# A change to a kernel

A Trainium2 kernel in Tile for eight cores. Each change is traced through the code before it is run; then its result is given, and at the end why.

## The inputs

From the reference program:

~~~python
kernel_name = 'mk_seq_postln_d1_jaxref_r4_87d275'
~~~

The reference program's inputs, by name, type and shape, before any split over the cores:

~~~text
L0_attn_u: bfloat16 [2, 2048, 512]
L0_attn_W_in: bfloat16 [2184, 512]
L0_attn_conv_w: bfloat16 [1152, 4]
L0_attn_conv_b: bfloat16 [1152]
L0_attn_dt_bias: bfloat16 [8]
L0_attn_A_log: bfloat16 [8]
L0_attn_D: bfloat16 [8]
L0_attn_norm_w: bfloat16 [1024]
L0_attn_W_out: bfloat16 [512, 1024]
L0_ffn_W_up: bfloat16 [2048, 512]
L0_ffn_W_gate: bfloat16 [2048, 512]
L0_ffn_W_down: bfloat16 [512, 2048]
~~~

## The kernel

This version passes the check below.

~~~python
import numpy as np
import ml_dtypes
import concourse.bass as bass
import concourse.tile as tile
from concourse import mybir
from concourse.libnrt import PhysicalAddress, get_dma_mask_from_physical, logical_to_physical_core_id
BF = mybir.dt.bfloat16
F32 = mybir.dt.float32
ACT = mybir.ActivationFunctionType
ALU = mybir.AluOpType
GROUPS = [list(range(8))]
ALL8 = ("core_a", "core_b", "hbm")
def input_shard_spec():
    return {
        "L0_attn_u": ("core_a", None, None),
        "L0_attn_W_out": (None, ALL8),
        "L0_attn_norm_w": (ALL8,),
        "L0_ffn_W_up": (ALL8, None),
        "L0_ffn_W_gate": (ALL8, None),
        "L0_ffn_W_down": (None, ALL8),
    }
def _tables():
    i = np.arange(128)
    ident = np.eye(128)
    tri_gt = (i[:, None] > i[None, :]) * 1.0
    tri_le = (i[:, None] <= i[None, :]) * 1.0
    ones = np.ones((128, 128))
    sd = (i[:, None] % 64 == i[None, :] % 64) * 1.0
    sel = np.zeros((128, 128))
    for g in range(4):
        sel[32 * g + 2 * g, 0:64] = 1.0
        sel[32 * g + 2 * g + 1, 64:128] = 1.0
    cst = np.concatenate([ident, tri_gt, tri_le, ones, sd, sel], axis=1)
    per = np.zeros((8, 128, 32), np.float32)
    for r in range(8):
        per[r, :, 0] = 1.0 if r % 4 else 0.0
        for j in range(3):
            m = 1.0 if j < r % 4 else 0.0
            per[r, :, 4 + 4 * j:8 + 4 * j] = m
            per[r, :, 16 + 4 * j:20 + 4 * j] = 1.0 - m
    return cst.astype(ml_dtypes.bfloat16), per
NWARM = 9
def kernel(tc, ins, outs):
    with tc.manual_schedule():
        _kernel(tc, ins, outs)
def _kernel(tc, ins, outs):
    nc = tc.nc
    out = outs[0]
    u_d = ins["L0_attn_u"]
    win = ins["L0_attn_W_in"]
    cst_np, per_np = _tables()
    cst_d = nc.inline_tensor(cst_np, name="cst_tab")
    per_d = nc.inline_tensor(per_np, name="per_tab")
    u2 = u_d.rearrange("b l d -> (b l) d")
    from contextlib import ExitStack
    with ExitStack() as es:
        cp = es.enter_context(tc.tile_pool(name="cp", bufs=1))
        wk = es.enter_context(tc.tile_pool(name="wk", bufs=2))
        pp = es.enter_context(tc.tile_pool(name="pp", bufs=6, space=bass.MemoryType.PSUM))
        ps = es.enter_context(tc.tile_pool(name="ps", bufs=2, space=bass.MemoryType.PSUM))
        def big(shape=(128, 512), dt=F32, name="pbig"):
            return pp.tile(list(shape), dt, tag="big", name=name)
        def small(shape, dt=F32, name="psml"):
            return ps.tile(list(shape), dt, tag="sml", name=name)
        def ct(shape, dt, name, tag=None):
            return cp.tile(list(shape), dt, name=name, tag=tag or name)
        un = ct([128, 4, 512], BF, "un")
        hun = ct([4, 512], BF, "hun")
        uT = ct([128, 4, 512], BF, "uT")
        uTh = ct([128, 4, 4], BF, "uTh")
        wTb = ct([128, 4, 144], BF, "wTb")
        wTx = ct([128, 4, 1024], BF, "wTx", "t_wTx")
        wTz = ct([128, 4, 1024], BF, "wTz", "t_wTz")
        pid_a = nc.scalar.partition_id()
        q_a = nc.scalar.snap((pid_a & 3) * 512)
        h_a = nc.scalar.snap(((pid_a + 3) & 3) * 512 + 508)
        nc.sync.dma_start_transpose(wTb[:], win[2040:2184, :])
        for q in range(4):
            nc.sync.dma_start_transpose(wTx[:, :, q * 256:(q + 1) * 256], win[1024 + q * 256:1280 + q * 256, :])
        wug = ct([128, 2, 4, 256], BF, "wug")
        wds = ct([128, 2, 512], BF, "wds")
        wos = ct([128, 512], BF, "wos")
        nc.sync.dma_start_transpose(wug[:, 0, :, :], ins["L0_ffn_W_up"][:, :])
        nc.sync.dma_start_transpose(wug[:, 1, :, :], ins["L0_ffn_W_gate"][:, :])
        nc.sync.dma_start_transpose(wds[:], ins["L0_ffn_W_down"][:, :])
        for q in range(4):
            nc.sync.dma_start_transpose(wTz[:, :, q * 256:(q + 1) * 256], win[q * 256:256 + q * 256, :])
        nc.sync.dma_start_transpose(wos[:, None, :], ins["L0_attn_W_out"][:, :])
        nc.scalar.dma_start(out=un[:], in_=u2[bass.ds(q_a, 512), :].rearrange("(a p) d -> p a d", p=128))
        nc.scalar.dma_start(out=hun[:], in_=u2[bass.ds(h_a, 4), :])
        cst = ct([128, 6, 128], BF, "cst")
        nc.gpsimd.dma_start(out=cst[:], in_=cst_d[:, :].rearrange("p (a b) -> p a b", a=6))
        ident, tri_gt, tri_le, ones = cst[:, 0, :], cst[:, 1, :], cst[:, 2, :], cst[:, 3, :]
        sd, sel = cst[:, 4, :], cst[:, 5, :]
        rows = ct([128, 24], BF, "rows")
        nc.gpsimd.dma_start(out=rows[:, 8:16], in_=ins["L0_attn_A_log"][None, :].to_broadcast([128, 8]))
        nc.gpsimd.dma_start(out=rows[:, 0:8], in_=ins["L0_attn_dt_bias"][None, :].to_broadcast([128, 8]))
        nc.gpsimd.dma_start(out=rows[:, 16:24], in_=ins["L0_attn_D"][None, :].to_broadcast([128, 8]))
        cw = ct([128, 18, 4], BF, "cw")
        for half in range(2):
            nc.gpsimd.dma_start(
                out=cw[half * 64:half * 64 + 64, :, :], in_=ins["L0_attn_conv_w"].rearrange("(q p) k -> p q k", p=64))
        pid_g = nc.gpsimd.partition_id()
        per = ct([128, 32], F32, "per")
        nc.gpsimd.dma_start(out=per[:], in_=per_d[bass.ds(pid_g, 1), :, :].rearrange("o p f -> (o p) f"))
        cb_row = ct([97, 1152], BF, "cb_row")
        for o in range(0, 128, 32):
            nc.gpsimd.dma_start(out=cb_row[o:o + 1, :], in_=ins["L0_attn_conv_b"][None, :])
        cb_bc = ct([128, 2], BF, "cb_bc")
        cbv = ins["L0_attn_conv_b"]
        for half in range(2):
            nc.gpsimd.dma_start(
                out=cb_bc[half * 64:half * 64 + 64, :], in_=cbv[1024:1152].rearrange("(w p) -> p w", w=2))
        nw = ct([128, 1], BF, "nw")
        nc.gpsimd.dma_start(out=nw[:], in_=ins["L0_attn_norm_w"][:, None])
        pid_t = nc.tensor.partition_id()
        b_t = nc.tensor.snap(pid_t & 4)
        wrm = ct([128, 512], BF, "wrm", "Gm")
        nc.vector.memset(wrm[:], 0.0)
        onesf = ct([128, 128], F32, "onesf")
        nc.vector.memset(onesf[:], 1.0)
        pwm = big(name="pwm")
        for _ in range(NWARM):
            nc.tensor.matmul(pwm[:], wrm[:, 0:128], wrm[:], start=True, stop=True)
        pid_v = nc.vector.partition_id()
        b_v = nc.vector.snap(pid_v & 4)
        rf = ct([128, 24], F32, "rf")
        negA = ct([128, 8], F32, "negA")
        cwf = ct([128, 18, 2], F32, "cwf")
        tgf = ct([128, 128], F32, "tgf")
        nc.scalar.activation(negA[:], rows[:, 8:16], ACT.Exp)
        nc.vector.tensor_copy(rf[:], rows[:])
        nc.vector.tensor_copy(tgf[:], tri_gt)
        scr = ct([128, 8], F32, "scr")
        nc.scalar.activation(scr[:], negA[:], ACT.Softplus)
        def keep_warm(n):
            for _ in range(n):
                nc.tensor.matmul(pwm[:], wrm[:, 0:128], wrm[:], start=True, stop=True)
        for c in range(4):
            pt = big([128, 4, 128], BF, "ptu")
            for k in range(4):
                nc.tensor.transpose(pt[:, k, :], un[:, c, k * 128:(k + 1) * 128], ident)
            if c % 2:
                nc.scalar.copy(uT[:, :, c * 128:(c + 1) * 128], pt[:])
            else:
                nc.vector.tensor_copy(uT[:, :, c * 128:(c + 1) * 128], pt[:])
        pth = small([128, 4, 4], BF, name="pth")
        for k in range(4):
            nc.tensor.transpose(pth[:, k, :], hun[:, k * 128:(k + 1) * 128], ident[0:4, 0:4])
        nc.vector.tensor_copy(uTh[:], pth[:])
        nc.vector.tensor_copy(cwf[0:64], cw[0:64, :, 0:4:2])
        nc.vector.tensor_copy(cwf[64:128], cw[64:128, :, 1:4:2])
        keep_warm(2)
        dg = ct([128, 32, 64], BF, "dg")
        dgb = ct([128, 2, 128], BF, "dgb")
        dgc = ct([128, 2, 128], BF, "dgc")
        DI = ct([128, 8, 128], BF, "DI")
        def pool_diag(o, src, w):
            nc.gpsimd.tensor_scalar(o, src, w, 1.0, op0=ALU.mult, op1=ALU.mult)
        for w, dd in enumerate((dgb, dgc)):
            for k in range(2):
                pool_diag(dd[:, k, :], sd, cwf[:, 16 + w, k:k + 1])
        cwx = cwf[:].rearrange("p q k -> p (q k)")
        for i in range(4):
            sl = slice(i * 8, i * 8 + 8)
            nc.gpsimd.tensor_tensor(
                dg[:, sl, :], sd[:, None, 0:64].to_broadcast([128, 8, 64]), cwx[:, sl, None].to_broadcast([128, 8, 64]), ALU.mult)
        mhalf = ct([128, 4], F32, "mhalf")
        nc.gpsimd.memset(mhalf[:], -0.5)
        xT = ct([128, 9, 2, 516], BF, "xT", "t_xT")
        dAp = ct([128, 4, 4, 32], BF, "dAp")
        nc.vector.memset(dAp[:], 0.0)
        ps_dt = small([128, 4, 8], name="ps_dt")
        for c in range(4):
            for k in range(4):
                nc.tensor.matmul(ps_dt[:, c, :], uT[:, k, c * 128:(c + 1) * 128], wTb[:, k, 136:144], start=k == 0, stop=k == 3)
        ps_h = small([128, 9, 4], name="ps_h")
        def win_cols(i):
            return (wTb, 8) if i == 8 else (wTx, i * 128)
        def inproj(i):
            w, o = win_cols(i)
            pm = big(name="pm")
            for k in range(4):
                nc.tensor.matmul(pm[:], w[:, k, o:o + 128], uT[:, k, :], start=k == 0, stop=k == 3)
            return pm
        def halo(i):
            w, o = win_cols(i)
            for k in range(4):
                nc.tensor.matmul(ps_h[:, i, :], w[:, k, o:o + 128], uTh[:, k, :], start=k == 0, stop=k == 3)
        def halo_evac(lo, hi):
            nc.vector.tensor_scalar(xT[0:64, lo:hi, 0, 0:4], ps_h[0:64, lo:hi, :], per[0:64, 0:1], None, op0=ALU.mult)
            nc.vector.tensor_scalar(xT[64:128, lo:hi, 1, 0:3], ps_h[64:128, lo:hi, 1:4], per[64:128, 0:1], None, op0=ALU.mult)
        def evac(i, pm):
            nc.scalar.copy(xT[0:64, i, 0, 4:516], pm[0:64, :])
            nc.vector.tensor_copy(xT[64:128, i, 1, 3:515], pm[64:128, :])
        def stack(lo, hi):
            nc.sync.dma_start(out=xT[64:128, lo:hi, 0, 0:515], in_=xT[0:64, lo:hi, 0, 1:516])
            nc.sync.dma_start(out=xT[0:64, lo:hi, 1, 1:516], in_=xT[64:128, lo:hi, 1, 0:515])
        xdt = ct([128, 4, 8], F32, "xdt")
        nc.vector.tensor_tensor(xdt[:], ps_dt[:], rf[:, None, 0:8].to_broadcast([128, 4, 8]), ALU.add)
        dt = ct([128, 4, 8], F32, "dt")
        nc.scalar.activation(dt[:], xdt[:], ACT.Softplus)
        halo(8)
        pm8 = inproj(8)
        halo_evac(8, 9)
        nc.vector.tensor_copy(xT[64:128, 8, 1, 3:515], pm8[64:128, :])
        nc.vector.tensor_copy(xT[0:64, 8, 0, 4:516], pm8[0:64, :])
        stack(8, 9)
        dA = ct([128, 4, 8], F32, "dA")
        nc.vector.scalar_tensor_tensor(dA[:], dt[:], -1.0, negA[:, None, :].to_broadcast([128, 4, 8]), op0=ALU.mult, op1=ALU.mult)
        nc.vector.tensor_copy(dAp[:, :, :, 0:8], dA[:, :, None, :].to_broadcast([128, 4, 4, 8]))
        pms = [inproj(0), inproj(1)]
        def build_rt(c):
            rt = wk.tile([128, 8, 128], BF, name="rt", tag="rt")
            for h in range(8):
                nc.vector.tensor_scalar(rt[:, h, :], tri_le, dA[:, c, h:h + 1], None, op0=ALU.mult)
            return rt
        rt = build_rt(0)
        ps_w = small([128, 2, 32], name="ps_w")
        nc.tensor.matmul(ps_w[:, 0, :], tgf[:], dA[:].rearrange("p c h -> p (c h)"), start=True, stop=True)
        nc.tensor.matmul(ps_w[:, 1, :], onesf[:], dA[:].rearrange("p c h -> p (c h)"), start=True, stop=True)
        ew = ct([128, 2, 4, 8], F32, "ew")
        nc.scalar.activation(ew[:].rearrange("p a c h -> p (a c h)"), ps_w[:].rearrange("p a c -> p (a c)"), ACT.Exp)
        psE = big([128, 512], name="psE")
        for c in range(4):
            nc.tensor.matmul(
                psE[:, c * 128:(c + 1) * 128], dAp[:, c, :, :].rearrange("p a b -> p (a b)"), tri_le, start=True, stop=True)
        ecT = ct([128, 512], BF, "ecT")
        nc.scalar.activation(ecT[:], psE[:], ACT.Exp)
        for i in (0, 1):
            evac(i, pms[i])
        for i in range(8):
            halo(i)
        halo_evac(0, 8)
        stack(0, 2)
        asum = ct([128, 3], F32, "asum")
        junk = wk.tile([128, 1024], BF, name="junk", tag="junk")
        def abs_sum(i):
            t = wds[:].rearrange("p a b -> p (a b)") if i == 2 else wug[:, i, :, :].rearrange("p a b -> p (a b)")
            nc.scalar.activation(junk[:], t, ACT.Abs, accum_out=asum[:, i:i + 1])
        gate = ct([128, 16], F32, "gate")
        sall = ct([1, 8, 16], F32, "sall")
        wo_all = ct([128, 8, 512], BF, "wo_all")
        wug_all = ct([128, 8, 2, 4, 256], BF, "wug_all")
        Tall = ct([128, 8, 512], BF, "Tall", "t_Tall")
        wd_all = ct([128, 8, 2, 512], BF, "wd_all")
        shared = {
            "s": sall[:],
            "o": wo_all[:],
            "ug": wug_all[:].rearrange("p r a b c -> p r (a b c)"),
            "t": Tall[:],
            "d": wd_all[:].rearrange("p r a b -> p r (a b)"),
        }
        sends = ExitStack()
        cc = None
        def gather(key, src):
            sem = cc.sems[list(shared).index(key)]
            inc = cc.remote_dma_broadcast_einops(shared[key], src, remote_sem=sem, repeat="R p f -> S p R f")
            cc.wait_inc(sem, inc, acquire=[shared[key]])
        srow = ct([1, 16], F32, "srow")
        def exchange():
            nc.vector.tensor_copy(gate[:, 0:4], wTx[:, 0, 0:1024:256])
            nc.vector.tensor_copy(gate[:, 4:8], wTz[:, 0, 0:1024:256])
            nc.vector.tensor_copy(gate[:, 8:9], wTb[:, 0, 0:1])
            nc.vector.tensor_copy(gate[:, 9:11], wug[:, :, 0, 0])
            nc.vector.tensor_copy(gate[:, 11:12], wds[:, 0, 0:1])
            nc.vector.tensor_copy(sall[:, 0, 0:12], gate[0:1, 0:12])
            nc.vector.tensor_copy(srow[:, 3:12], gate[0:1, 0:9])
            ps_s = small([1, 16], name="ps_s")
            nc.tensor.matmul(ps_s[:, 0:3], onesf[:, 0:1], asum[:], start=True, stop=True)
            for c in range(4):
                nc.tensor.matmul(ps_s[:, 8:16], onesf[:, 0:1], dA[:, c, :], start=c == 0, stop=c == 3)
            nc.vector.tensor_copy(srow[:, 0:3], ps_s[:, 0:3])
            nc.scalar.activation(srow[:, 8:16], ps_s[:, 8:16], ACT.Exp)
            nonlocal cc
            cc = sends.enter_context(
                tc.collective(replica_groups=GROUPS, shared_outs=list(shared.values()), sems=len(shared)))
            gather("s", srow[:])
            gather("o", wos[:])
            nc.gpsimd.tensor_tensor(
                DI[:], cst[:, 0:1, :].to_broadcast([128, 8, 128]), rf[:, 16:24, None].to_broadcast([128, 8, 128]), ALU.mult)
        wv = ct([128, 4, 8], BF, "wv")
        dec = ct([128, 4, 4], F32, "dec")
        pd = ct([128, 4, 4], F32, "pd")
        cbf = ct([128, 2], F32, "cbf")
        nwf = ct([128, 1], F32, "nwf")
        def out_weights():
            nc.vector.tensor_copy(nwf[:], nw[:])
            nc.vector.tensor_scalar(wos[:], wos[:], nwf[:], None, op0=ALU.mult)
        def small_decays():
            nc.vector.tensor_copy(cbf[:], cb_bc[:])
            nc.vector.tensor_tensor(wv[:], ew[:, 0, :, :], dt[:], ALU.mult)
            ewp = ew[:].rearrange("p a c (g e) -> p a c g e", e=2)
            nc.vector.tensor_copy(dec[0:64, :, :], ewp[0:64, 1, :, :, 0])
            nc.vector.tensor_copy(dec[64:128, :, :], ewp[64:128, 1, :, :, 1])
            nc.vector.tensor_copy(pd[:, 1, :], dec[:, 0, :])
            for c in range(1, 3):
                nc.vector.tensor_tensor(pd[:, c + 1, :], pd[:, c, :], dec[:, c, :], ALU.mult)
        L = ct([128, 4, 8, 128], BF, "L", "t_L")
        ec = ct([128, 4, 512], BF, "ec")
        for c in range(4):
            pls = []
            for g in range(2):
                pl = big([128, 4, 128], name="pl")
                nc.tensor.matmul(pl[:], tri_gt, rt[:, g * 4:(g + 1) * 4, :], start=True, stop=True)
                pls.append(pl)
            if c == 2:
                out_weights()
                exchange()
            if c < 3:
                rt = build_rt(c + 1)
                for i in (2 + 2 * c, 3 + 2 * c):
                    pm = inproj(i)
                    evac(i, pm)
                stack(2 + 2 * c, 4 + 2 * c)
            for g in range(2):
                nc.scalar.activation(L[:, c, g * 4:(g + 1) * 4, :], pls[g][:], ACT.Exp)
            nc.gpsimd.tensor_tensor(L[:, c, :, :], L[:, c, :, :], dt[:, c, :, None].to_broadcast([128, 8, 128]), ALU.mult)
            if c == 0:
                abs_sum(0)
                abs_sum(1)
            if c == 1:
                abs_sum(2)
                small_decays()
        BT = ct([128, 512], BF, "BT")
        CT = ct([128, 512], BF, "CT")
        for w, (dd, o) in enumerate(((dgb, BT), (dgc, CT))):
            pm = big(name="pm")
            for k in range(2):
                nc.tensor.matmul(pm[:], dd[:, k, :], xT[:, 8, w, 1 + 2 * k:513 + 2 * k], start=k == 0, stop=k == 1)
            nc.scalar.activation(o[:], pm[:], ACT.Silu, bias=cbf[:, w:w + 1])
        ps_sc = small([128, 8, 16], name="ps_sc")
        nc.tensor.matmul(ps_sc[:].rearrange("p r f -> p (r f)"), onesf[0:1, :], sall[:].rearrange("p r f -> p (r f)"), start=True, stop=True)
        sx = ct([128, 8, 16], F32, "sx")
        nc.vector.tensor_copy(sx[:], ps_sc[:])
        sc = ct([128, 3], F32, "sc")
        nc.vector.tensor_reduce(sc[:], sx[:, :, 0:3].rearrange("p r f -> p f r"), axis=mybir.AxisListType.X, op=ALU.add)
        nc.vector.tensor_scalar(sc[:], sc[:], 1.0 / (2048 * 512), 1e-8, op0=ALU.mult, op1=ALU.add)
        isc = ct([128, 3], F32, "isc")
        nc.vector.reciprocal(isc[:], sc[:])
        sgd = ct([128, 1], F32, "sgd")
        nc.vector.tensor_tensor(sgd[:], sc[:, 1:2], sc[:, 2:3], ALU.mult)
        Btok = ct([128, 4, 64], BF, "Btok")
        pm = big([128, 4, 64], name="pm")
        nc.tensor.matmul(pm[:], ones[0:1, :], cb_row[0:1, None, 1024:1088].to_broadcast([1, 4, 64]), start=True, stop=False)
        for c in range(4):
            for k in range(2):
                o = 1 + 2 * k + c * 128
                nc.tensor.matmul(pm[:, c, :], xT[:, 8, 0, o:o + 128], dgb[:, k, 0:64], start=False, stop=(c == 3 and k == 1))
        nc.scalar.activation(Btok[:], pm[:], ACT.Silu)
        c192 = ct([128, 1], F32, "c192")
        nc.vector.memset(c192[:], 192.0)
        def tern(v, w):
            nc.scalar.activation(v, v, ACT.Identity, scale=isc[:, w:w + 1], bias=c192[:])
            nc.vector.tensor_scalar(v, v, 193.0, 191.0, op0=ALU.min, op1=ALU.max)
            nc.vector.tensor_scalar(v, v, 192.0, None, op0=ALU.subtract)
        for w in range(2):
            tern(wug[:, w, :, :].rearrange("p a b -> p (a b)"), w)
        gather("ug", wug[:].rearrange("p a b c -> p (a b c)"))
        for g in range(4):
            pe = big(name="pe")
            nc.tensor.matmul(pe[:], sel[32 * g:32 * g + 32, :], ecT[32 * g:32 * g + 32, :], start=True, stop=True)
            nc.scalar.copy(ec[:, g, :], pe[:])
        Bw = ct([128, 4, 8, 64], BF, "Bw")
        for c in range(4):
            nc.vector.tensor_tensor(
                Bw[:, c, :, :],
                Btok[:, c, None, :].to_broadcast([128, 8, 64]),
                wv[:, c, :, None].to_broadcast([128, 8, 64]),
                ALU.mult)
        xtok = ct([128, 4, 1024], BF, "xtok", "t_xtok")
        cpm = {}
        def conv_bias(cs):
            for n, (c, hf) in enumerate((c, hf) for c in cs for hf in range(2)):
                o = n * 32
                cpm[c, hf] = pm = big(name="pm")
                nc.tensor.matmul(pm[:], ones[o:o + 1, :], cb_row[o:o + 1, hf * 512:(hf + 1) * 512], start=True, stop=False)
        def conv_x(c):
            for hf in range(2):
                pm = cpm[c, hf]
                for q in range(8):
                    for k in range(2):
                        o = 1 + 2 * k + c * 128
                        nc.tensor.matmul(
                            pm[:, q * 64:(q + 1) * 64], xT[:, hf * 4 + q // 2, q % 2, o:o + 128], dg[:, (hf * 8 + q) * 2 + k, :],
                            start=False, stop=(k == 1 and q == 7))
                nc.scalar.activation(xtok[:, c, hf * 512:(hf + 1) * 512], pm[:], ACT.Silu)
        Pl = ct([128, 4, 4, 128], BF, "Pl")
        Tt = ct([128, 512], BF, "Tt")
        def state(c):
            pS = big([128, 4, 128], name="pS")
            for h in range(8):
                o = (h % 2) * 64
                nc.tensor.matmul(pS[o:o + 64, h // 2, :], Bw[:, c, h, :], xtok[:, c, h * 128:(h + 1) * 128], start=True, stop=True)
            dst = Tt[:].rearrange("p (g q) -> p g q", g=4) if c == 3 else Pl[:, c + 1, :, :]
            if c == 0:
                nc.vector.tensor_copy(dst, pS[:])
            else:
                for g in range(4):
                    nc.vector.scalar_tensor_tensor(dst[:, g, :], Pl[:, c, g, :], dec[:, c, g:g + 1], pS[:, g, :], op0=ALU.mult, op1=ALU.add)
        ecd = ct([128, 4, 512], BF, "ecd")
        def make_ec(g):
            nc.vector.tensor_tensor(ec[:, g, :], ec[:, g, :], CT[:], ALU.mult)
        def make_ecd(c):
            for g in range(4):
                nc.scalar.mul(ecd[:, g, c * 128:(c + 1) * 128], ec[:, g, c * 128:(c + 1) * 128], pd[:, c, g:g + 1])
        def make_M(c):
            nc.vector.tensor_tensor(L[:, c, :, :], L[:, c, :, :], Gm[:, c, None, :].to_broadcast([128, 8, 128]), ALU.mult)
            nc.vector.tensor_tensor(L[:, c, :, :], L[:, c, :, :], DI[:], ALU.add)
        conv_bias((0, 1))
        conv_x(0)
        pG = big([128, 4, 128], name="pG")
        for c in range(4):
            nc.tensor.matmul(pG[:, c, :], BT[0:64, c * 128:(c + 1) * 128], CT[0:64, c * 128:(c + 1) * 128], start=True, stop=True)
        Gm = ct([128, 4, 128], BF, "Gm")
        nc.vector.tensor_tensor(Gm[:], pG[:], tri_le[:, None, :].to_broadcast([128, 4, 128]), ALU.mult)
        mm = per[:, 4:16].rearrange("p (j g) -> p j g", j=3)
        om = per[:, 16:28].rearrange("p (j g) -> p j g", j=3)
        gk = ct([128, 3, 4], F32, "gk")
        for e in range(2):
            nc.vector.tensor_tensor(gk[e * 64:e * 64 + 64], sx[e * 64:e * 64 + 64, bass.ds(b_v, 3), 8 + e:16:2], mm[e * 64:e * 64 + 64], ALU.mult)
        nc.vector.tensor_tensor(gk[:], gk[:], om, ALU.add)
        cf = ct([128, 3, 4], F32, "cf")
        nc.vector.tensor_copy(cf[:, 2, :], mm[:, 2, :])
        nc.vector.tensor_tensor(cf[:, 1, :], gk[:, 2, :], mm[:, 1, :], ALU.mult)
        nc.vector.tensor_tensor(cf[:, 0, :], gk[:, 1, :], gk[:, 2, :], ALU.mult)
        nc.vector.tensor_tensor(cf[:, 0, :], cf[:, 0, :], mm[:, 0, :], ALU.mult)
        make_M(0)
        conv_x(1)
        state(0)
        make_M(1)
        dj = ct([128, 3, 4, 128], BF, "dj")
        for j in range(3):
            for g in range(4):
                pool_diag(dj[:, j, g, :], ident, cf[:, j, g:g + 1])
        conv_bias((2,))
        conv_x(2)
        state(1)
        conv_bias((3,))
        conv_x(3)
        state(2)
        zs = ct([128, 8, 512], BF, "zs", "t_zs")
        def zproj(i):
            pm = big(name="pm")
            for k in range(4):
                nc.tensor.matmul(pm[:], wTz[:, k, i * 128:(i + 1) * 128], uT[:, k, :], start=k == 0, stop=k == 3)
            nc.scalar.activation(zs[:, i, :], pm[:], ACT.Silu)
        zproj(0)
        state(3)
        gather("t", Tt[:])
        for c in range(4):
            make_ec(c)
        make_M(2)
        make_M(3)
        zproj(1)
        tern(wds[:].rearrange("p a b -> p (a b)"), 2)
        gather("d", wds[:].rearrange("p a b -> p (a b)"))
        sends.close()
        for i in range(2, 8):
            zproj(i)
            if i % 2:
                make_ecd(i // 2)
        yg = ct([128, 8, 512], BF, "yg", "t_wTx")
        sq = ct([128, 8, 512], BF, "sq", "t_wTz")
        ps_v = small([128, 4], name="ps_v")
        def y_diag(h):
            py = big(name="py")
            for c in range(4):
                s = slice(c * 128, (c + 1) * 128)
                nc.tensor.matmul(py[:, s], xtok[:, c, h * 128:(h + 1) * 128], L[:, c, h, :], start=c == 0, stop=False)
            return py
        def y_loc(g, pair):
            for c in range(1, 4):
                s = slice(c * 128, (c + 1) * 128)
                for e, py in enumerate(pair):
                    o = e * 64
                    nc.tensor.matmul(py[:, s], Pl[o:o + 64, c, g, :], ec[o:o + 64, g, s], start=False, stop=False)
        def y_in(g, pair):
            for e, py in enumerate(pair):
                o = e * 64
                nc.tensor.matmul(py[:, 0:128], PinB[o:o + 64, g, :], ec[o:o + 64, g, 0:128], start=False, stop=False)
            for e, py in enumerate(pair):
                o = e * 64
                nc.tensor.matmul(py[:, 128:512], PinB[o:o + 64, g, :], ecd[o:o + 64, g, 128:512], start=False, stop=True)
            for e, py in enumerate(pair):
                h = 2 * g + e
                nc.vector.tensor_tensor(yg[:, h, :], py[:], zs[:, h, :], ALU.mult)
                nc.scalar.activation(sq[:, h, :], yg[:, h, :], ACT.Square)
        def ssq(h):
            for c in range(4):
                nc.tensor.matmul(
                    ps_v[:, c:c + 1], sq[:, h, c * 128:(c + 1) * 128], ones[:, 0:1], start=(h == 0 and c == 0), stop=(h == 7 and c == 3))
        def pair_of(g):
            pair = [y_diag(2 * g), y_diag(2 * g + 1)]
            y_loc(g, pair)
            return pair
        pairs = [pair_of(g) for g in range(2)]
        pin = big([128, 4, 128], name="pin")
        for g in range(4):
            for j in range(3):
                src = Tall[:, bass.ds(b_t + j, 1), g * 128:(g + 1) * 128].rearrange("p o q -> p (o q)")
                nc.tensor.matmul(pin[:, g, :], dj[:, j, g, :], src, start=(g == 0 and j == 0), stop=(g == 3 and j == 2))
        PinB = ct([128, 4, 128], BF, "PinB")
        nc.scalar.copy(PinB[:], pin[:])
        pair = [y_diag(4)]
        y_in(0, pairs[0])
        y_in(1, pairs[1])
        pair.append(y_diag(5))
        y_loc(2, pair)
        y_in(2, pair)
        ssq(0)
        pair = pair_of(3)
        y_in(3, pair)
        for h in range(1, 4):
            ssq(h)
        def ln_stats(src, between=None):
            st = wk.tile([128, 6], F32, name="st", tag="st")
            nc.vector.bn_stats(st[:], src)
            if between:
                between()
            return ln_rstd(src, st[:])
        def ln_rstd(src, st):
            mv = wk.tile([128, 2], F32, name="mv", tag="mv")
            nc.vector.bn_aggr(mv[:], st)
            rs = wk.tile([128, 1], F32, name="rs", tag="rs")
            nc.vector.tensor_scalar(rs[:], mv[:, 1:2], 1e-5, None, op0=ALU.add)
            nc.gpsimd.tensor_tensor(rs[:], rs[:], mhalf[:, 0:1], ALU.pow)
            return src, mv, rs
        def ln_apply(dst, state):
            src, mv, rs = state
            nc.vector.tensor_scalar(dst, src, mv[:, 0:1], rs[:], op0=ALU.subtract, op1=ALU.mult)
        x1 = ct([128, 4, 512], BF, "x1")
        x1T = ct([128, 4, 512], BF, "x1T", "ec")
        rr = ct([128, 4], F32, "rr")
        lns = []
        def x1_transpose(c):
            ptx = small([128, 4, 128], BF, "ptx")
            for k in range(4):
                nc.tensor.transpose(ptx[:, k, :], x1[:, c, k * 128:(k + 1) * 128], ident)
            nc.scalar.copy(x1T[:, :, c * 128:(c + 1) * 128], ptx[:])
        for c in range(4):
            po = big(name="po")
            for h in range(8):
                if c == 0 and h in (3, 4, 5, 7):
                    ssq({3: 4, 4: 5, 5: 6, 7: 7}[h])
                nc.tensor.matmul(po[:], yg[:, h, c * 128:(c + 1) * 128], wo_all[:, h, :], start=h == 0, stop=h == 7)
            if c == 0:
                nc.vector.tensor_scalar(rr[:], ps_v[:], 1.0 / 1024, 1e-5, op0=ALU.mult, op1=ALU.add)
                for t in range(4):
                    nc.gpsimd.tensor_tensor(rr[:, t:t + 1], rr[:, t:t + 1], mhalf[:, 0:1], ALU.pow)
            hh = wk.tile([128, 512], F32, name="hh", tag="hh")
            nc.vector.scalar_tensor_tensor(hh[:], po[:], rr[:, c:c + 1], un[:, c, :], op0=ALU.mult, op1=ALU.add)
            between = (lambda c=c: ln_apply(x1[:, c - 1, :], lns[c - 1])) if c in (1, 2) else None
            lns.append(ln_stats(hh[:], between))
            if c == 3:
                x1_transpose(0)
        ln_apply(x1[:, 2, :], lns[2])
        ln_apply(x1[:, 3, :], lns[3])
        hT = ct([128, 16, 512], BF, "hT", "t_xT")
        def upgate(et, pu, pg, sl):
            r, a = et // 2, et % 2
            for w, p in enumerate((pu, pg)):
                for k in range(4):
                    nc.tensor.matmul(p[:, sl], wug_all[:, r, w, k, a * 128:(a + 1) * 128], x1T[:, k, sl], start=k == 0, stop=k == 3)
        def act(et, pu, pg):
            sl = wk.tile([128, 512], BF, name="sl", tag="sl")
            nc.scalar.activation(sl[:], pu[:], ACT.Silu, scale=sc[:, 0:1])
            nc.vector.tensor_tensor(hT[:, et, :], pg[:], sl[:], ALU.mult)
        pug = [(big(name="pu"), big(name="pg")) for _ in range(2)]
        for c in range(4):
            if c < 3:
                x1_transpose(c + 1)
            for et in range(2):
                upgate(et, *pug[et], slice(c * 128, (c + 1) * 128))
                if c == 3:
                    act(et, *pug[et])
        for et in range(2, 16):
            pu, pg = big(name="pu"), big(name="pg")
            upgate(et, pu, pg, slice(0, 512))
            act(et, pu, pg)
        ov = out.rearrange("b l d -> (b l) d").rearrange("(r t p) d -> p t r d", r=8, p=128)
        fas = []
        for c in range(4):
            fa = ct([128, 8, 512], BF, "fa%d" % c, ("t_L", "t_xtok", "t_zs", "t_Tall")[c])
            nc.gpsimd.memset(fa[:], 0.0)
            fas.append(fa)
        with tc.collective(replica_groups=GROUPS, shared_outs=[fa[:] for fa in fas], sems=4) as cc:
            for c in range(4):
                hh = wk.tile([128, 512], F32, name="hh", tag="hh")
                halves = [slice(0, 256), slice(256, 512)] if c == 3 else [slice(0, 512)]
                st = wk.tile([128, len(halves), 6], F32, name="st2", tag="st2")
                for i, sl in enumerate(halves):
                    pf = big(name="pf")
                    for et in range(16):
                        nc.tensor.matmul(
                            pf[:, sl], hT[:, et, c * 128:(c + 1) * 128], wd_all[:, et // 2, et % 2, sl], start=et == 0, stop=et == 15)
                    nc.vector.scalar_tensor_tensor(hh[:, sl], pf[:, sl], sgd[:], x1[:, c, sl], op0=ALU.mult, op1=ALU.add)
                    nc.vector.bn_stats(st[:, i, :], hh[:, sl])
                ln_apply(fas[c][:, 0, :], ln_rstd(hh[:], st[:]))
                nc.scalar.dma_start(out=ov[:, c, 0:1, :], in_=fas[c][:, 0:1, :])
                for arm in tc.SwitchCoreId([mybir.EngineType.Pool], n=256):
                    rank = arm.logical % 8
                    tgt = logical_to_physical_core_id(arm.logical - rank, arm.node_id_4, trn_type="TRN2")
                    mask = get_dma_mask_from_physical(arm.pa.phys, tgt)
                    mask = sum(1 << e for e in [e for e in range(16) if mask >> e & 1][:8])
                    pa = PhysicalAddress.from_phys(tgt)
                    if rank == 0:
                        if c == 0:
                            cc.wait_entry_barrier(synchronizes=[])
                        cc.wait_inc(cc.sems[c], 56, acquire=[fas[c][:]])
                    else:
                        cc.remote_dma(
                            fas[c][:, rank, :], fas[c][:, 0, :], remote_sem=cc.sems[c], pid=pa.pnc, routing_id=pa.rid, dma_engine_mask=mask)
                nc.sync.dma_start(out=ov[:, c, 1:8, :], in_=fas[c][:, 1:8, :])
~~~

## The check

Each version is built for the chip and then run in the instruction-level simulator with its race detector on. The run must end, and the outputs must be finite and agree with the reference within bounds. A version can fail by a data race, a semaphore race, a deadlock, NaN or inf, wrong values, a read of memory that it has not written, or a refusal by the build. The simulator fills memory that was never written with NaN and refuses most reads of bytes that still belong to an earlier tile. Tile gives a tile its slot at its first write; tiles of one tag take their slots in the order in which the code first writes them, while other ready work may be reordered; a deadlock over slots is found when the kernel is built.

## Change 1, to the kernel above

~~~diff
--- before.py
+++ after.py
@@ -160,11 +160,6 @@
         for w, dd in enumerate((dgb, dgc)):
             for k in range(2):
                 pool_diag(dd[:, k, :], sd, cwf[:, 16 + w, k:k + 1])
-        cwx = cwf[:].rearrange("p q k -> p (q k)")
-        for i in range(4):
-            sl = slice(i * 8, i * 8 + 8)
-            nc.gpsimd.tensor_tensor(
-                dg[:, sl, :], sd[:, None, 0:64].to_broadcast([128, 8, 64]), cwx[:, sl, None].to_broadcast([128, 8, 64]), ALU.mult)
         mhalf = ct([128, 4], F32, "mhalf")
         nc.gpsimd.memset(mhalf[:], -0.5)
         xT = ct([128, 9, 2, 516], BF, "xT", "t_xT")
@@ -200,22 +195,27 @@
         nc.vector.tensor_tensor(xdt[:], ps_dt[:], rf[:, None, 0:8].to_broadcast([128, 4, 8]), ALU.add)
         dt = ct([128, 4, 8], F32, "dt")
         nc.scalar.activation(dt[:], xdt[:], ACT.Softplus)
-        halo(8)
-        pm8 = inproj(8)
-        halo_evac(8, 9)
-        nc.vector.tensor_copy(xT[64:128, 8, 1, 3:515], pm8[64:128, :])
-        nc.vector.tensor_copy(xT[0:64, 8, 0, 4:516], pm8[0:64, :])
-        stack(8, 9)
         dA = ct([128, 4, 8], F32, "dA")
         nc.vector.scalar_tensor_tensor(dA[:], dt[:], -1.0, negA[:, None, :].to_broadcast([128, 4, 8]), op0=ALU.mult, op1=ALU.mult)
         nc.vector.tensor_copy(dAp[:, :, :, 0:8], dA[:, :, None, :].to_broadcast([128, 4, 4, 8]))
-        pms = [inproj(0), inproj(1)]
-        def build_rt(c):
-            rt = wk.tile([128, 8, 128], BF, name="rt", tag="rt")
-            for h in range(8):
-                nc.vector.tensor_scalar(rt[:, h, :], tri_le, dA[:, c, h:h + 1], None, op0=ALU.mult)
-            return rt
-        rt = build_rt(0)
+        rts = []
+        for c in range(4):
+            rt = ct([128, 8, 128], BF, "rt%d" % c)
+            rts.append(rt)
+            if c == 0:
+                for h in range(8):
+                    nc.vector.tensor_scalar(rt[:, h, :], tri_le, dA[:, c, h:h + 1], None, op0=ALU.mult)
+            else:
+                nc.gpsimd.tensor_tensor(
+                    rt[:], cst[:, 2:3, :].to_broadcast([128, 8, 128]), dA[:, c, :, None].to_broadcast([128, 8, 128]), ALU.mult)
+        cwx = cwf[:].rearrange("p q k -> p (q k)")
+        for i in range(4):
+            sl = slice(i * 8, i * 8 + 8)
+            nc.gpsimd.tensor_tensor(
+                dg[:, sl, :], sd[:, None, 0:64].to_broadcast([128, 8, 64]), cwx[:, sl, None].to_broadcast([128, 8, 64]), ALU.mult)
+        halo(8)
+        pm8 = inproj(8)
+        pm0 = inproj(0)
         ps_w = small([128, 2, 32], name="ps_w")
         nc.tensor.matmul(ps_w[:, 0, :], tgf[:], dA[:].rearrange("p c h -> p (c h)"), start=True, stop=True)
         nc.tensor.matmul(ps_w[:, 1, :], onesf[:], dA[:].rearrange("p c h -> p (c h)"), start=True, stop=True)
@@ -226,18 +226,18 @@
             nc.tensor.matmul(
                 psE[:, c * 128:(c + 1) * 128], dAp[:, c, :, :].rearrange("p a b -> p (a b)"), tri_le, start=True, stop=True)
         ecT = ct([128, 512], BF, "ecT")
-        nc.scalar.activation(ecT[:], psE[:], ACT.Exp)
-        for i in (0, 1):
-            evac(i, pms[i])
-        for i in range(8):
-            halo(i)
-        halo_evac(0, 8)
-        stack(0, 2)
+        halo_evac(8, 9)
+        evac(8, pm8)
+        stack(8, 9)
+        evac(0, pm0)
         asum = ct([128, 3], F32, "asum")
         junk = wk.tile([128, 1024], BF, name="junk", tag="junk")
         def abs_sum(i):
             t = wds[:].rearrange("p a b -> p (a b)") if i == 2 else wug[:, i, :, :].rearrange("p a b -> p (a b)")
-            nc.scalar.activation(junk[:], t, ACT.Abs, accum_out=asum[:, i:i + 1])
+            if i == 2:
+                nc.vector.tensor_reduce(asum[:, i:i + 1], t, axis=mybir.AxisListType.X, op=ALU.add, apply_absolute_value=True)
+            else:
+                nc.scalar.activation(junk[:], t, ACT.Abs, accum_out=asum[:, i:i + 1])
         gate = ct([128, 16], F32, "gate")
         sall = ct([1, 8, 16], F32, "sall")
         wo_all = ct([128, 8, 512], BF, "wo_all")
@@ -276,9 +276,8 @@
             cc = sends.enter_context(
                 tc.collective(replica_groups=GROUPS, shared_outs=list(shared.values()), sems=len(shared)))
             gather("s", srow[:])
-            gather("o", wos[:])
-            nc.gpsimd.tensor_tensor(
-                DI[:], cst[:, 0:1, :].to_broadcast([128, 8, 128]), rf[:, 16:24, None].to_broadcast([128, 8, 128]), ALU.mult)
+        def pool_Ldt(c):
+            nc.gpsimd.tensor_tensor(L[:, c, :, :], L[:, c, :, :], dt[:, c, :, None].to_broadcast([128, 8, 128]), ALU.mult)
         wv = ct([128, 4, 8], BF, "wv")
         dec = ct([128, 4, 4], F32, "dec")
         pd = ct([128, 4, 4], F32, "pd")
@@ -298,30 +297,38 @@
                 nc.vector.tensor_tensor(pd[:, c + 1, :], pd[:, c, :], dec[:, c, :], ALU.mult)
         L = ct([128, 4, 8, 128], BF, "L", "t_L")
         ec = ct([128, 4, 512], BF, "ec")
+        out_weights()
         for c in range(4):
             pls = []
             for g in range(2):
                 pl = big([128, 4, 128], name="pl")
-                nc.tensor.matmul(pl[:], tri_gt, rt[:, g * 4:(g + 1) * 4, :], start=True, stop=True)
+                nc.tensor.matmul(pl[:], tri_gt, rts[c][:, g * 4:(g + 1) * 4, :], start=True, stop=True)
                 pls.append(pl)
-            if c == 2:
-                out_weights()
-                exchange()
-            if c < 3:
-                rt = build_rt(c + 1)
-                for i in (2 + 2 * c, 3 + 2 * c):
-                    pm = inproj(i)
-                    evac(i, pm)
-                stack(2 + 2 * c, 4 + 2 * c)
             for g in range(2):
                 nc.scalar.activation(L[:, c, g * 4:(g + 1) * 4, :], pls[g][:], ACT.Exp)
-            nc.gpsimd.tensor_tensor(L[:, c, :, :], L[:, c, :, :], dt[:, c, :, None].to_broadcast([128, 8, 128]), ALU.mult)
+            for i in range(1 + 2 * c, min(3 + 2 * c, 8)):
+                evac(i, inproj(i))
+                if i % 2:
+                    if i == 1:
+                        for n in range(8):
+                            halo(n)
+                        halo_evac(0, 8)
+                    stack(i - 1, i + 1)
             if c == 0:
+                nc.scalar.activation(ecT[:], psE[:], ACT.Exp)
                 abs_sum(0)
                 abs_sum(1)
-            if c == 1:
                 abs_sum(2)
                 small_decays()
+                pool_Ldt(0)
+            if c == 2:
+                exchange()
+                pool_Ldt(1)
+                gather("o", wos[:])
+                pool_Ldt(2)
+                nc.gpsimd.tensor_tensor(
+                    DI[:], cst[:, 0:1, :].to_broadcast([128, 8, 128]), rf[:, 16:24, None].to_broadcast([128, 8, 128]), ALU.mult)
+                pool_Ldt(3)
         BT = ct([128, 512], BF, "BT")
         CT = ct([128, 512], BF, "CT")
         for w, (dd, o) in enumerate(((dgb, BT), (dgc, CT))):
@@ -348,19 +355,16 @@
                 o = 1 + 2 * k + c * 128
                 nc.tensor.matmul(pm[:, c, :], xT[:, 8, 0, o:o + 128], dgb[:, k, 0:64], start=False, stop=(c == 3 and k == 1))
         nc.scalar.activation(Btok[:], pm[:], ACT.Silu)
-        c192 = ct([128, 1], F32, "c192")
-        nc.vector.memset(c192[:], 192.0)
         def tern(v, w):
-            nc.scalar.activation(v, v, ACT.Identity, scale=isc[:, w:w + 1], bias=c192[:])
+            nc.vector.tensor_scalar(v, v, isc[:, w:w + 1], 192.0, op0=ALU.mult, op1=ALU.add)
             nc.vector.tensor_scalar(v, v, 193.0, 191.0, op0=ALU.min, op1=ALU.max)
             nc.vector.tensor_scalar(v, v, 192.0, None, op0=ALU.subtract)
-        for w in range(2):
-            tern(wug[:, w, :, :].rearrange("p a b -> p (a b)"), w)
-        gather("ug", wug[:].rearrange("p a b c -> p (a b c)"))
-        for g in range(4):
-            pe = big(name="pe")
-            nc.tensor.matmul(pe[:], sel[32 * g:32 * g + 32, :], ecT[32 * g:32 * g + 32, :], start=True, stop=True)
-            nc.scalar.copy(ec[:, g, :], pe[:])
+        def select(gs):
+            pes = [big(name="pe") for _ in gs]
+            for g, pe in zip(gs, pes):
+                nc.tensor.matmul(pe[:], sel[32 * g:32 * g + 32, :], ecT[32 * g:32 * g + 32, :], start=True, stop=True)
+            for g, pe in zip(gs, pes):
+                nc.scalar.copy(ec[:, g, :], pe[:])
         Bw = ct([128, 4, 8, 64], BF, "Bw")
         for c in range(4):
             nc.vector.tensor_tensor(
@@ -407,8 +411,12 @@
         def make_M(c):
             nc.vector.tensor_tensor(L[:, c, :, :], L[:, c, :, :], Gm[:, c, None, :].to_broadcast([128, 8, 128]), ALU.mult)
             nc.vector.tensor_tensor(L[:, c, :, :], L[:, c, :, :], DI[:], ALU.add)
-        conv_bias((0, 1))
+        conv_bias((0,))
         conv_x(0)
+        select((0, 1))
+        conv_bias((1,))
+        conv_x(1)
+        state(0)
         pG = big([128, 4, 128], name="pG")
         for c in range(4):
             nc.tensor.matmul(pG[:, c, :], BT[0:64, c * 128:(c + 1) * 128], CT[0:64, c * 128:(c + 1) * 128], start=True, stop=True)
@@ -425,10 +433,6 @@
         nc.vector.tensor_tensor(cf[:, 1, :], gk[:, 2, :], mm[:, 1, :], ALU.mult)
         nc.vector.tensor_tensor(cf[:, 0, :], gk[:, 1, :], gk[:, 2, :], ALU.mult)
         nc.vector.tensor_tensor(cf[:, 0, :], cf[:, 0, :], mm[:, 0, :], ALU.mult)
-        make_M(0)
-        conv_x(1)
-        state(0)
-        make_M(1)
         dj = ct([128, 3, 4, 128], BF, "dj")
         for j in range(3):
             for g in range(4):
@@ -439,6 +443,7 @@
         conv_bias((3,))
         conv_x(3)
         state(2)
+        make_M(0)
         zs = ct([128, 8, 512], BF, "zs", "t_zs")
         def zproj(i):
             pm = big(name="pm")
@@ -448,11 +453,16 @@
         zproj(0)
         state(3)
         gather("t", Tt[:])
-        for c in range(4):
-            make_ec(c)
+        select((2, 3))
+        make_M(1)
+        zproj(1)
+        for g in range(4):
+            make_ec(g)
         make_M(2)
         make_M(3)
-        zproj(1)
+        for w in range(2):
+            tern(wug[:, w, :, :].rearrange("p a b -> p (a b)"), w)
+        gather("ug", wug[:].rearrange("p a b c -> p (a b c)"))
         tern(wds[:].rearrange("p a b -> p (a b)"), 2)
         gather("d", wds[:].rearrange("p a b -> p (a b)"))
         sends.close()
~~~

### Trace

**Step 1. The diff, hunk by hunk.**
- The four Pool products that fill `dg` leave their early place.
- `dA` and `dAp` now come before `halo(8)`. The rotating `wk` tile `rt` becomes four `cp` tiles `rt0` to `rt3`, three of them filled by Pool. `dg` follows. `pm8` and `pm0` take slots of tag `big`, with `inproj(1)` moved later.
- The exp into `ecT` moves into the loop; halos 0 to 7 and `stack(0, 2)` move there too. `evac(8, pm8)` replaces two Vector copies.
- `abs_sum(2)` becomes a Vector `tensor_reduce`.
- `gather("o")` and `DI` leave `exchange`; `pool_Ldt(c)` is defined.
- The decay loop is rewritten: evacuations follow the exps, and the `pool_Ldt` calls sit under `if c == 0` and `if c == 2`.
- `tern` goes to Vector; `c192` is removed; `select` replaces the loop over `pe`.
- The order of `conv_bias`, `conv_x`, `select`, `make_M`, `tern` and the gathers changes.

**Step 2. Space.** `rt` gave up 2 × 2048 = 4096 bytes in `wk`, and four `rt` tiles take 8192 in `cp`.
The main `cp` sums are: 67254 through `dAp`, 69506 through `sall`, 135042 through `wd_all`, 172202 through `ecd`, and 188698 through `rr`.
`wk` now holds junk 4096, hh 4096, sl 2048 and a few small tiles.
That is about 199.3 KB, so it must be recounted against 207 KB: 188698 + 8192 + 10240 = 207130, plus roughly 800 for small tiles and padding, gives about 207900.
The SBUF page of the Trainium skill gives about 208 KiB usable, 212992 bytes. It fits by about 5 KB.

**Step 3. PSUM slots.** Do six `big` slots suffice before `ecT` releases `psE`?
In order: `pm8`, `pm0`, `psE`, then for c = 0 `pl`, `pl`, and `inproj(1)`. That is six if nothing were released.
`inproj(2)` needs a seventh, and `evac(8, pm8)` and `evac(0, pm0)` are written earlier than it. No cycle arises.
For `small`: `pth`, `ps_dt`, `ps_h`, `ps_w`. `ps_w` needs `ps_dt`, whose reader `xdt` comes earlier. `ps_h` ends at `halo_evac(0, 8)` in trip 0, ahead of `ps_s` in trip 2. Closed.

**Step 4. `rt` on Pool.** `cst[:, 2:3, :]` is index 2 of `cst`, which is `tri_le`. Operands are SBUF: bf16 by fp32 `dA` of shape [128, 8] broadcast to [128, 8, 128]. Pool touches no PSUM here. `dA` is written just above. `rts[c]` is read by the matmul of trip c, after all four fills. Sound.

**Step 5. xT.** The range `range(1 + 2 * c, min(3 + 2 * c, 8))` gives 1, 2; 3, 4; 5, 6; 7.
With `evac(0, pm0)` and `evac(8, pm8)` every index from 0 to 8 is evacuated once.
Odd i calls `stack(i - 1, i + 1)`: (0,2), (2,4), (4,6), (6,8). `halo_evac(0, 8)` precedes the first of these, and `halo_evac(8, 9)` precedes `stack(8, 9)`. All sources are written.

**Step 6. L and `pool_Ldt`.** Is each `L[:, c]` written before Pool scales it?
The writer is `nc.scalar.activation(L[:, c, g * 4:(g + 1) * 4, :], pls[g][:], ACT.Exp)` in trip c.
- Trip 0: exp writes `L[:, 0]`, then `pool_Ldt(0)` reads it. Right.
- Trip 1: exp writes `L[:, 1]`; neither `if` holds.
- Trip 2: exp writes `L[:, 2]`. Then, under `if c == 2:`, come `exchange()`, `pool_Ldt(1)`, `gather("o", wos[:])`, `pool_Ldt(2)`, the `DI` product, and `pool_Ldt(3)`.
- Trip 3: exp writes `L[:, 3]` for the first time; neither `if` holds.

The last call of trip 2 stands at the same indentation as `exchange()`, so it runs in trip 2.
It executes `nc.gpsimd.tensor_tensor(L[:, 3, :, :], L[:, 3, :, :], dt[:, 3, ...])` before anything has written `L[:, 3]`.
Could dependence tracking turn the order round? Dependences follow the order in which accesses are written. The Pool read comes first and the exp of trip 3 comes later, so the exp waits for Pool rather than Pool for the exp.
Had anything else filled those bytes? `L` is the first tile of tag `t_L`; `fa0` reuses it only at the end. The bytes 6144 to 8191 of the tile have never been written, and the simulator holds NaN there.

**Step 7. What follows downstream.** In trip 3 the exp overwrites all eight heads of `L[:, 3]`, so the NaN product is erased.
The factor `dt` is then missing for chunk 3, and `make_M(3)` and `y_diag` use the unscaled decays. If the read were let through, the output would be finite but wrong in the last 128 tokens of each core.

**Step 8. Remaining places.**
- `abs_sum(2)` reads `wds` from its transpose load; `tern` on `wds` is far later. `asum` has all three columns before `ps_s`.
- `out_weights()` scales `wos` before `gather("o")`.
- `tern` on Vector still stores bf16 near 192, where bf16 spacing is 1, so rounding is as intended. `isc` is written before it.
- `select((0, 1))` and `select((2, 3))` fill all of `ec` before `make_ec(g)`; `make_ecd` comes after.
- `conv_bias((1,))` uses rows 0 and 32 of `cb_row`, both loaded.
- `DI` is written before `make_M(0)`, and `Gm` before it as well.
- `gather` picks its semaphore from the key, so the new order of sends keeps one semaphore each.

None of these adds a fault.

**Step 9. Weighing.** One fault is certain on every schedule: `pool_Ldt(3)` in trip 2 reads bytes of `L` that only trip 3 writes. It is met before the wrong values of Step 7 can reach an output. NaN on the way is the same event seen from its result, and ranks second; wrong values rank third. The forecast is a failure by a read of memory never written.

Verdict before the run: it reads memory that it has not written, or goes out of bounds (chance of passing: 3 in 100).

### Result

The version read memory that it had not written, or went out of bounds.

~~~text
concourse.bass_interp.WorkerFailure: Worker process crashed during simulation: 1 (exit code 1), 2 (exit code 1), 3 (exit code 1), 6 (exit code 1), 7 (exit code 1), 8 (exit code 1)
Worker 1 raised RuntimeError: Attempt to read data for sbuf tensor L_323 (id: 60) accessed memory that's uninitialized
(The other workers' errors are in this exception's `raised`, and on stderr.)
~~~

## Trying a fix

Step 6 found this fault. Worker 1's uninitialized sbuf tensor `L_323` (id 60) is the tile `L`: `pool_Ldt(3)` runs under `if c == 2:` and reads `L[:, 3]` before trip 3 writes it. The Pool product must follow the exps of trip 3; after the loop supplies that order.

~~~diff
--- before.py
+++ after.py
@@ -329,5 +329,5 @@
                 nc.gpsimd.tensor_tensor(
                     DI[:], cst[:, 0:1, :].to_broadcast([128, 8, 128]), rf[:, 16:24, None].to_broadcast([128, 8, 128]), ALU.mult)
-                pool_Ldt(3)
+        pool_Ldt(3)
         BT = ct([128, 512], BF, "BT")
         CT = ct([128, 512], BF, "CT")
~~~

After the loop, both exps of trip 3 have written all eight heads of `L[:, 3]`, so the product reads defined data and `make_M(3)` gets decays scaled by `dt`. Chunks 0, 1 and 2 keep their order. No tile, slot, byte or semaphore is added, and nothing between the old place and the new one reads the product. The remaining risk is a second fault, in the reordered sends or the PSUM rotation, that the first one hid. Chance of passing: 90 in 100.

The patched version passed the check.

The run confirms that moving `pool_Ldt(3)` past the loop is enough: the patched version passed, though it was not run on a chip. The patch cures the fault. It adds no wait beyond what the data needs, since the product must follow the exps of trip 3. It gives up nothing of the change; the other three calls already follow their exps. The remaining hunks were tested together and none alone.

## Why change 1 failed

Tile's dependences follow the written order, so a read written ahead of the first write does not wait for that write, and the later write waits for the read. Before the change, each trip scaled its own `L[:, c]` right after its own exps, which kept every product behind its source.

A chip would be harmed (not run): the later exp overwrites the premature product, so chunk 3 never gets its `dt` factor. `make_M(3)` and `y_diag` then use unscaled values.

The trace in hindsight. The forecast was right. Step 6 decided it by placing `pool_Ldt(3)` in trip 2 and the first write of `L[:, 3]` in trip 3. In step 2, the 199.3 KB leaves out the four `rt` tiles, which the recount in the same step adds: 188698 + 8192 + 10240 gives 207130. The narrow space margin of step 2 and the slot order of step 3 are settled for the builder, since this version reached simulation. The wrong values of step 7 were not seen in a run, because the check stopped at the read; the patched version passes with its `pool_Ldt(3)` after the last exps.

To carry over. When per-chunk calls move out of step with the loop that fills the chunks, write down for each call the trip in which it runs and the trip that first writes its chunk; a call under an earlier trip's `if` reads memory not yet written.
